# A change to a kernel

A Trainium2 kernel in raw Bass. Each change is traced through the code before it is run; then its result is given, and at the end why.

## The inputs

From the reference program:

~~~python
kernel_name = 'mk_perceiver_d1_seqx_r4_047d55'
~~~

The reference program's inputs, by name, type and shape:

~~~text
x: float32 [2, 64, 512]
ctx_2048: float32 [2, 1024, 512]
mask_BxSxS2_ff0: float32 [2, 64, 1024]
L0_xattn_wq: float32 [512, 512]
L0_xattn_bq: float32 [512]
L0_xattn_wk: float32 [512, 512]
L0_xattn_bk: float32 [512]
L0_xattn_wv: float32 [512, 512]
L0_xattn_bv: float32 [512]
L0_xattn_wo: float32 [512, 512]
L0_xattn_bo: float32 [512]
L0_attn_Wkd: float32 [128, 512]
L0_attn_bkd: float32 [128]
L0_attn_Wqd: float32 [384, 512]
L0_attn_bqd: float32 [384]
L0_attn_Wku: float32 [2048, 128]
L0_attn_bku: float32 [2048]
L0_attn_Wvu: float32 [2048, 128]
L0_attn_bvu: float32 [2048]
L0_attn_Wqu: float32 [2048, 384]
L0_attn_bqu: float32 [2048]
L0_attn_Wkr: float32 [1024, 512]
L0_attn_bkr: float32 [1024]
L0_attn_Wqr: float32 [1024, 384]
L0_attn_bqr: float32 [1024]
L0_attn_Wo: float32 [512, 2048]
L0_attn_bo: float32 [512]
L0_ffn_gate_w: float32 [16, 512]
L0_ffn_gate_b: float32 [16]
L0_ffn_w1_shared: float32 [512, 352]
L0_ffn_w2_shared: float32 [352, 512]
L0_ffn_w3_shared: float32 [512, 352]
L0_ffn_w1_routed: float32 [16, 512, 352]
L0_ffn_w2_routed: float32 [16, 352, 512]
L0_ffn_w3_routed: float32 [16, 512, 352]
~~~

## The kernel

This version passes the check below. Parts that the changes do not touch are left out, as marked.

~~~python
from contextlib import ExitStack
import concourse.bass as bass
from concourse import mybir
F32 = mybir.dt.float32
F32R = mybir.dt.float32r
BF16 = mybir.dt.bfloat16
ALU = mybir.AluOpType
ACT = mybir.ActivationFunctionType
AX = mybir.AxisListType
P = 128
B, S, D = 2, 64, 512
KEYS = 1024
KT = D // P
XH, XD = 16, 32
NPAIR = XH // 2
H, DH, DR = 16, 128, 64
DQ = 384
QT = DQ // P
HG = 4
NE, TOPK, FH = 16, 4, 352
FT = 3
FP = FT * P
CH = 512
ITEM = 2048
RAW = 3
ERAW = 4
QMAX, QEPS = 127.0, 1e-8
ROUND = 1.5 * 2.0 ** 23
NEG = -1e30
X_SCALE = XD ** -0.5
M_SCALE = (DH + DR) ** -0.5
W13 = 2 * KT * FH
W2 = FT * D
def build(nc, a, out):
    ctx = ExitStack()
    with ctx:
        def sb(name, shape, dt=F32):
            return ctx.enter_context(nc.sbuf_tensor(name, shape, dt))
        def sem(name):
            return ctx.enter_context(nc.semaphore(name))
        raw = sb("raw", [P, RAW, ITEM])
        area = sb("area", [P, 17408])
        hl = sb("hl", [P, 2 * (W13 + W2) * 2], F32R)
        kbuf = area[:, 0:4096].rearrange("p (g k) -> p g k", g=4)
        vbuf = [area[:, 4096 * (1 + b):4096 * (2 + b)].rearrange("p (t n) -> p t n", t=8) for b in range(B)]
# ... lines 46 to 51 left out
        EW = W13 + W2
        raws = raw[:, :, :].rearrange("p r n -> p (r n)")
        slots = [area[:, EW * i:EW * (i + 1)] for i in range(3)] + [raws[:, 0:EW]]
        eraw13 = [t[:, 0:W13] for t in slots]
        eraw2 = [t[:, W13:EW] for t in slots]
        qT = area[:, 9216:11264].rearrange("p (h t) -> p h t", h=H)
        kT = area[:, 11264:13312].rearrange("p (h t) -> p h t", h=H)
# ... lines 59 to 61 left out
        def pair(base):
            return [hl[:, base:base + ITEM], hl[:, base + ITEM:base + 2 * ITEM]]
# ... lines 64 to 66 left out
        def halves_of(g, lo_, hi_):
            return [hl[:, (2 * (1 - g) + i) * EW + lo_:(2 * (1 - g) + i) * EW + hi_] for i in range(2)]
        e13 = [halves_of(g, 0, W13) for g in range(2)]
        e2 = [halves_of(g, W13, EW) for g in range(2)]
        x = sb("x", [P, D])
        y = sb("y", [P, D])
# ... lines 73 to 113 left out
        stage = [y[:, :], ob[:, :]]
        h1c = [tmp[:, 0:FH], ob[:, 0:FH]]
        vv = [mask[:, 0:FH], mask[:, 512:512 + FH]]
        h3 = [qd[:, 0:FP], qd[:, 512:512 + FP]]
        hT = [t[:, 0:FT, :] for t in cT]
        proj = [ctx.enter_context(nc.psum_tensor(f"proj{i}", [P, 512], F32)) for i in range(2)]
        sps = ctx.enter_context(nc.psum_tensor("sps", [P, 1024], F32))
        tps = [ctx.enter_context(nc.psum_tensor(f"tps{i}", [P, 512], F32)) for i in range(2)]
        pvp = ctx.enter_context(nc.psum_tensor("pvp", [P, 512], F32))
        misc = ctx.enter_context(nc.psum_tensor("misc", [P, 512], F32))
# ... lines 124 to 126 left out
        wop = tps[0]
        h2p = [sps[:, 0:FH], sps[:, 512:512 + FH]]
        raw_in = [sem(f"raw_in{i}") for i in range(RAW)]
        hi_done, lo_done, hi_dve, lo_pool = sem("hi_done"), sem("lo_done"), sem("hi_by_dve"), sem("lo_by_pool")
# ... lines 131 to 159 left out
        pad_ready, tri_ready, qr_zero = sem("pad_ready"), sem("tri_ready"), sem("qr_zero")
        e13_in = [sem(f"e13_in{g}") for g in range(ERAW)]
        e2_in = [sem(f"e2_in{g}") for g in range(ERAW)]
        f_hi13, f_lo13, f_hi2, f_lo2 = sem("f_hi13"), sem("f_lo13"), sem("f_hi2"), sem("f_lo2")
        f_h1, f_h2, f_h1c, f_v, f_silu, f_h3 = sem("f_h1_mm"), sem("f_h2_mm"), sem("f_h1_copied"), sem("f_product"), sem("f_silu"), sem("f_h3")
        f_t, f_thi, f_tlo, f_out = sem("f_t_mm"), sem("f_t_hi"), sem("f_t_lo"), sem("f_out_mm")
        res_ready, out_done = sem("result_ready"), sem("out_done")
        stream = [(a["wk"], ITEM), (a["ctx"][0], ITEM), (a["wv"], ITEM)] + [(a["ctx"][c], ITEM) for c in (1, 2, 3)]
        N_X = len(stream)
# ... lines 169 to 174 left out
        CTX_Q = [1, 3, 4, 5]
        WD_Q, WKR_Q, WQR_Q, WKU_Q, WVU_Q, WQU_Q, WOM_Q = 6, 7, 9, 11, 12, 13, 17
        HI_DVE, LO_POOL = WOM_Q + 2, (WOM_Q + 1, WOM_Q + 2, WOM_Q + 3)
        def hi_count(q):
            return q + 1 - (q > HI_DVE)
        def split_at(q):
            if q in LO_POOL:
                return lo_pool, LO_POOL.index(q) + 1
            return lo_done, q + 1 - sum(p < q for p in LO_POOL)
# ... lines 184 to 200 left out
        def rows(v):
            return v.partition_broadcast(P)
        def e_of(w, e):
            return w[e] if isinstance(e, int) else w[bass.ds(e, 1)].rearrange("e d n -> (e d) n")
        @block.sync
        def _(sp):
            def item(q):
                if q >= RAW:
                    sp.wait_ge(lo_done, q - RAW + 1)
                sp.dma_start(raw[:, q % RAW, 0:stream[q][1]], stream[q][0]).then_inc(raw_in[q % RAW], 16)
            def expert(s, w1, w3, w2):
                sp.dma_start(eraw13[s][:, 0:KT * FH], w1.rearrange("(p k) n -> p (k n)", k=KT)).then_inc(e13_in[s], 16)
                sp.dma_start(eraw13[s][:, KT * FH:W13], w3.rearrange("(p k) n -> p (k n)", k=KT)).then_inc(e13_in[s], 16)
                sp.dma_start(eraw2[s][:, 0:2 * D].rearrange("p (t n) -> p t n", t=2),
                             w2[0:2 * P, :].rearrange("(t p) n -> p t n", p=P)).then_inc(e2_in[s], 16)
                sp.dma_start(eraw2[s][0:FH - 2 * P, 2 * D:3 * D], w2[2 * P:FH, :]).then_inc(e2_in[s], 16)
            def routed(s, n):
                sp.wait_ge(f_lo13, n - ERAW + 1)
                sp.wait_ge(f_lo2, n - ERAW + 1)
                expert(s, *(e_of(a[w], n - 1) for w in ("w1r", "w3r", "w2r")))
            for k in range(KT):
                for q in range(2):
                    c = slice(k * D, (k + 1) * D)
                    done = raw_in[q] if k == KT - 1 else first_in[KT * q + k]
                    sp.dma_start(raw[:, q, c], stream[q][0][:, c]).then_inc(done, 16)
            sp.dma_start(bkT[:, :], a["bkT"]).then_inc(bk_in, 16)
            sp.dma_start(x[:, :], a["x"]).then_inc(x_in, 16)
            item(2)
            sp.dma_start(wq_raw, a["wq"]).then_inc(wq_in, 16)
            sp.dma_start(bias_b[:, :], rows(a["bv"])).then_inc(bv_in, 16)
            item(3)
            sp.dma_start(bias_a[:, :], rows(a["bq"])).then_inc(bq_in, 16)
            sp.dma_start(wo_raw, a["wo"]).then_inc(wo_in, 16)
            item(4)
            sp.dma_start(mask[0:S, :], a["mask"][0:S, :]).then_inc(mask_in, 16)
            sp.dma_start(mask[S:P, :], a["mask"][0:S, :]).then_inc(mask_in, 16)
            item(5)
            sp.dma_start(hbias[:, :, :], a["hbias"]).then_inc(small_in, 16)
            sp.dma_start(gw[:, :, :], a["gw"]).then_inc(small_in, 16)
            sp.dma_start(gb[:, :], rows(a["gb"])).then_inc(small_in, 16)
            sp.dma_start(rope[:, :, :], a["rope"]).then_inc(small_in, 16)
            for q in range(6, 13):
                item(q)
            sp.wait_ge(pad_ready, 2)
            expert(0, a["w1s"], a["w3s"], a["w2s"])
            for q in range(WQU_Q, WOM_Q + 4):
                item(q)
            expert(1, a["w1r"][0], a["w3r"][0], a["w2r"][0])
            sp.wait_ge(pad_ready, 3)
            expert(2, a["w1r"][1], a["w3r"][1], a["w2r"][1])
            sp.wait_ge(pad_ready, 4)
            expert(3, a["w1r"][2], a["w3r"][2], a["w2r"][2])
            with sp.Fori(0, (NE - ERAW) // 4) as i:
                for j in range(4):
                    routed(j, 4 * i + 4 + j)
            routed(0, NE)
            sp.wait_ge(res_ready, 1)
            sp.dma_start(out, x[:, :]).then_inc(out_done, 16)
            sp.wait_ge(out_done, 16)
        def rotate(nceng, eng, t, b, step, base, done):
            tv = t.rearrange("p (h r) -> p h r", h=H)
            bv = b.rearrange("p (h r) -> p h r", h=H)
            half = DR // 2
            nceng.tensor_tensor(bv[:, :, 0:half], tv[:, :, half:DR],
                                rope[:, 1:2, 0:half].to_broadcast([P, H, half]), ALU.mult).then_inc(step, 1)
            nceng.tensor_tensor(bv[:, :, half:DR], tv[:, :, 0:half],
                                rope[:, 1:2, half:DR].to_broadcast([P, H, half]), ALU.mult).then_inc(step, 1)
            eng.wait_ge(step, base + 2)
            nceng.tensor_tensor(tv, tv, rope[:, 0:1, :].to_broadcast([P, H, DR]), ALU.mult).then_inc(step, 1)
            eng.wait_ge(step, base + 3)
            nceng.tensor_tensor(t, t, b, ALU.add).then_inc(done, 1)
        @block.gpsimd
        def _(gp):
            def inverse_deviation(n):
                gp.wait_ge(stats, n + 1)
                nc.gpsimd.tensor_scalar(small[:, 60:61], mv[:, 1:2], 1e-5, None, ALU.add).then_inc(vareps, 1)
                gp.wait_ge(vareps, n + 1)
                nc.gpsimd.tensor_tensor(small[:, 61:62], small[:, 60:61], power[:, :], ALU.pow).then_inc(rstd, 1)
            nc.gpsimd.memset(power[:, :], -0.5).then_inc(consts, 1)
            nc.gpsimd.memset(identb[:, :], 0.0).then_inc(consts, 1)
            nc.gpsimd.memset(ident[:, :], 0.0).then_inc(consts, 1)
            nc.gpsimd.memset(ones[:, :], 1.0).then_inc(consts, 1)
            gp.wait_ge(consts, 4)
            for m in (identb, ident):
                gp.affine_select(out=m[:, :], in_=m[:, :], compare_op=ALU.not_equal, fill=1.0, base=0,
                                 pattern=[[-1, P]], channel_multiplier=1).then_inc(consts, 1)
            inverse_deviation(0)
            nc.gpsimd.memset(qd[:, :], 0.0).then_inc(consts, 1)
            nc.gpsimd.memset(cmask[:, :], 0.0).then_inc(consts, 1)
            gp.wait_ge(consts, 8)
            gp.affine_select(out=cmask[:, :], in_=cmask[:, :], compare_op=ALU.is_ge, fill=NEG, base=0,
                             pattern=[[-1, P]], channel_multiplier=1).then_inc(consts, 1)
            gp.wait_ge(consts, 9)
            nc.gpsimd.memset(cmask[S:P, 0:S], NEG).then_inc(consts, 1)
            gp.wait_ge(consts, 10)
            gp.wait_ge(q_ready, 1)
            gp.dma_start(bias_a[:, :], rows(a["bo"])).then_inc(bo_in, 16)
            gp.wait_ge(s_red, NPAIR)
            gp.dma_start(mask[0:S, :], a["mask"][S:P, :]).then_inc(mask1_in, 16)
            gp.dma_start(mask[S:P, :], a["mask"][S:P, :]).then_inc(mask1_in, 16)
            gp.wait_ge(v_out, 16)
            gp.dma_start(bias_b[:, :], rows(a["bd"])).then_inc(bd_in, 16)
            gp.wait_ge(x_bias, 1)
            gp.dma_start(bias_a[:, :], rows(a["bom"])).then_inc(bom_in, 16)
            gp.wait_ge(pv_mm, 2 * NPAIR)
            for i in range(2):
                nc.gpsimd.memset(eraw2[i][96:P, 2 * D:3 * D], 0.0).then_inc(pad_ready, 1)
            gp.wait_ge(pad_ready, 2)
            gp.wait_ge(q_mm, 2)
            gp.dma_start(brope[:, 0:1024], rows(a["bkr"])).then_inc(brope_in, 16)
            gp.dma_start(brope[:, 1024:2048], rows(a["bqr"])).then_inc(brope_in, 16)
            inverse_deviation(1)
            gp.wait_ge(krn_r, 2)
            gp.wait_ge(small_in, 64)
            gp.wait_ge(s_mm, 2 * NPAIR)
            rotate(nc.gpsimd, gp, krn, qd[:, 0:1024], ropek_step, 0, kr_roped)
            gp.wait_ge(qrn_r, 2)
            rotate(nc.gpsimd, gp, qrn, qd[:, 1024:2048], ropeq_step, 0, qr_roped)
            gp.wait_ge(qr_roped, 1)
            nc.gpsimd.memset(qd[DR:P, 1024:2048], 0.0).then_inc(qr_zero, 1)
            gp.wait_ge(qr_zero, 1)
            gp.wait_ge(qrT_mm, 2)
            nc.gpsimd.memset(qrn[0:DR, :], 0.0).then_inc(qr_zero2, 1)
            gp.wait_ge(qr_zero2, 1)
            def lo(q, made, count):
                gp.wait_ge(made, count)
                nc.gpsimd.tensor_tensor(where[q][1][:, :], raw[:, q % RAW, :], where[q][0][:, :], ALU.subtract).then_inc(lo_pool, 1)
            lo(LO_POOL[0], hi_done, hi_count(LO_POOL[0]))
            gp.wait_ge(lo_pool, 1)
            gp.wait_ge(ms_mm, 4)
            nc.gpsimd.memset(eraw2[2][96:P, 2 * D:3 * D], 0.0).then_inc(pad_ready, 1)
            gp.wait_ge(pad_ready, 3)
            lo(LO_POOL[1], hi_dve, 1)
            gp.wait_ge(lo_pool, 2)
            lo(LO_POOL[2], hi_done, hi_count(LO_POOL[2]))
            gp.wait_ge(ma_mm, 4)
            gp.wait_ge(lo_pool, 3)
            nc.gpsimd.memset(tri, 1.0).then_inc(tri_ready, 1)
            gp.wait_ge(tri_ready, 1)
            gp.affine_select(out=tri, in_=tri, compare_op=ALU.is_gt, fill=0.0, base=0,
                             pattern=[[1, NE], [-1, NE]], channel_multiplier=0).then_inc(tri_ready, 1)
            gp.wait_ge(*split_at(len(stream) - 1))
            gp.wait_ge(tri_ready, 2)
            nc.gpsimd.memset(eraw2[3][96:P, 2 * D:3 * D], 0.0).then_inc(pad_ready, 1)
            gp.wait_ge(pad_ready, 4)
            inverse_deviation(2)
            def lo2(n, g, s):
                gp.wait_ge(f_hi2, n + 1)
                nc.gpsimd.tensor_tensor(e2[g][1], eraw2[s], e2[g][0], ALU.subtract).then_inc(f_lo2, 1)
            for n in range(3):
                lo2(n, n % 2, n % ERAW)
            with gp.Fori(0, (NE - 4) // 4) as i:
                for j in range(4):
                    lo2(4 * i + 3 + j, (3 + j) % 2, (3 + j) % ERAW)
            for n in (NE - 1, NE):
                lo2(n, n % 2, n % ERAW)
        @block.scalar
        def _(act):
            def copy(o, i):
                return nc.scalar.activation(o, i, ACT.Copy)
            def slot_free(q):
                before = [p for p in range(q) if order[p] == order[q]]
                if before:
                    act.wait_ge(*freed[before[-1]])
            def hi(q):
                w = stream[q][1]
                act.wait_ge(raw_in[q % RAW], 16 * (q // RAW + 1))
                slot_free(q)
                copy(where[q][0][:, 0:w], raw[:, q % RAW, 0:w]).then_inc(hi_done, 1)
            def k_evac(n):
                _, c, g = parts[n]
                act.wait_ge(proj_mm, n + 1)
                nc.scalar.activation(kbuf[:, g, (c % 2) * CH:(c % 2 + 1) * CH], proj[n % 2][:, :], ACT.Identity,
                                     bias=bkT[:, g:g + 1]).then_inc(k_out, 1)
            ks = [n for n, p in enumerate(parts) if p[0] == "K"]
            for k in range(KT):
                for q in range(2):
                    c = slice(k * D, (k + 1) * D)
                    act.wait_ge(raw_in[q] if k == KT - 1 else first_in[KT * q + k], 16)
                    copy(where[q][0][:, c], raw[:, q, c]).then_inc(hi_done if k == KT - 1 else hi_first, 1)
            act.wait_ge(bk_in, 16)
            k_evac(ks[0])
            hi(2)
            k_evac(ks[1])
            k_evac(ks[2])
            k_evac(ks[3])
            hi(3)
            def wT_evac(dst, n):
                for k2 in range(2):
                    act.wait_ge(wT_mm, 2 * n + k2 + 1)
                    copy(dst[:, 2 * k2:2 * k2 + 2, :].rearrange("p k n -> p (k n)"), tps[k2][:, :].bitcast(BF16)).then_inc(wT_ready, 1)
            hi(4)
            for n in ks[4:8]:
                k_evac(n)
            wT_evac(wqT, 0)
            hi(5)
            wT_evac(woT, 1)
            def exp_pair(w):
                act.wait_ge(nm_ready, w + 1)
                s = sbuf[:, w % 3, :]
                nc.scalar.activation(s, s, ACT.Exp, bias=nmax[:, 16 + w:17 + w], accum_out=rsum[:, w:w + 1]).then_inc(e_done, 1)
            def pt_evac(w):
                act.wait_ge(t_mm, 2 * w + 1)
                if w >= 2:
                    act.wait_ge(pv_mm, w - 1)
                copy(ptbuf[:, w % 2, 0:512], tps[0][:, :]).then_inc(pt_a, 1)
            kq = list(ks[8:])
            for u in range(NPAIR):
                exp_pair(u)
                if u:
                    k_evac(kq.pop(0))
                if u >= 2:
                    pt_evac(u - 2)
            k_evac(kq.pop(0))
            pt_evac(NPAIR - 2)
            pt_evac(NPAIR - 1)
            exp_pair(NPAIR)
            for u in range(1, NPAIR):
                w = NPAIR + u
                exp_pair(w)
                pt_evac(w - 1)
                if u in (1, 3, 5, 6):
                    hi(6 + (1, 3, 5, 6).index(u))
            pt_evac(2 * NPAIR - 1)
            def yT_hi(n):
                act.wait_ge(yT_mm, n)
                copy(yT[0][:, :, :].rearrange("p k t -> p (k t)"), misc[:, :]).then_inc(yTh_r, 1)
            yT_hi(1)
            hi(10)
            act.wait_ge(cT_mm, 1)
            copy(cT[0][:, :, :].rearrange("p k t -> p (k t)"), misc[:, :]).then_inc(cTh_r, 1)
            hi(11)
            hi(12)
            hi(13)
            def up_stage(n):
                act.wait_ge(up_mm, n + 1)
                if n >= 2:
                    act.wait_ge(up_t, n - 1)
                copy(stage[n % 2], up_ps[n % 2]).then_inc(up_nat, 1)
            def value_evac(j):
                act.wait_ge(vu_mm, j + 1)
                copy(vm[:, 4 * j:4 * j + 4, :].rearrange("p h d -> p (h d)"), proj[j % 2][:, :]).then_inc(vu_out, 1)
            for j in range(4):
                up_stage(j)
            value_evac(0)
            value_evac(1)
            hi(14)
            value_evac(2)
            value_evac(3)
            hi(15)
            up_stage(4)
            for j in range(2):
                act.wait_ge(krT_mm, j + 1)
                copy(krT[:, 4 * j:4 * j + 4, :].rearrange("p j t -> p (j t)"), proj[j][:, :]).then_inc(krT_r, 1)
            hi(16)
            up_stage(5)
            act.wait_ge(qrT_mm, 2)
            act.wait_ge(qr_zero, 1)
            for j in range(2):
                for e in range(2):
                    rr = slice(DR * e, DR * (e + 1))
                    copy(qrT[e][rr, 4 * j:4 * j + 4, :].rearrange("p j t -> p (j t)"), proj[j][rr, :]).then_inc(qrT_r, 1)
            up_stage(6)
            hi(17)
            def latent_exp(g):
                act.wait_ge(mneg, g + 1)
                for i in range(HG):
                    t = pg[g][:, P * i:P * (i + 1)]
                    nc.scalar.activation(t, t, ACT.Exp, bias=mst[:, 16 + HG * g + i:17 + HG * g + i], scale=M_SCALE,
                                         accum_out=mst[:, 32 + HG * g + i:33 + HG * g + i]).then_inc(me_done, 1)
            def latent_pT(g):
                act.wait_ge(mt_mm, g + 1)
                if g >= 2:
                    act.wait_ge(ma_mm, g - 1)
                copy(ptg[g % 2], ptp[g % 2]).then_inc(mt_r, 1)
            def attn_hi(g):
                act.wait_ge(ma_mm, g + 1)
                for i in range(HG):
                    h = HG * g + i
                    nc.scalar.activation(attnT[0][:, h, :], proj[g % 2][:, P * i:P * (i + 1)], ACT.Identity,
                                         bias=hbias[:, 2, h:h + 1]).then_inc(ma_hi, 1)
# ... lines 482 to 494 left out
            def hi13(n, g, s, turn, half):
                if half == 0:
                    act.wait_ge(e13_in[s], 32 * (turn + 1))
                    if not isinstance(n, int) or n >= 2:
                        act.wait_ge(f_h2, n - 1)
                c = slice(half * KT * FH, (half + 1) * KT * FH)
                copy(e13[g][0][:, c], eraw13[s][:, c]).then_inc(f_hi13, 1)
            def hi2(n, g, s, turn):
                act.wait_ge(e2_in[s], 32 * (turn + 1))
                if not isinstance(n, int) or n >= 2:
                    act.wait_ge(f_out, n - 1)
                copy(e2[g][0], eraw2[s]).then_inc(f_hi2, 1)
            def silu(m, g):
                act.wait_ge(f_v, m)
                nc.scalar.activation(vv[g], vv[g], ACT.Silu).then_inc(f_silu, 1)
            def t_hi(m):
                act.wait_ge(f_t, m + 1)
                copy(hT[0].rearrange("p k t -> p (k t)"), tps[0][:, 0:FP]).then_inc(f_thi, 1)
            def h1_copy(n, g, func=ACT.Copy):
                act.wait_ge(f_h1, n + 1)
                if not isinstance(n, int) or n >= 2:
                    act.wait_ge(f_h3, n - 1)
                nc.scalar.activation(h1c[g], proj[g][:, 0:FH], func).then_inc(f_h1c, 1)
            def step(n, g, s, turn, turn_next, last=False):
                if not isinstance(n, int) or n >= 2:
                    silu(n - 1, 1 - g)
                if not last:
                    hi13(n + 1, 1 - g, (s + 1) % ERAW, turn_next, 0)
                if last:
                    hi2(n, g, s, turn)
                t_hi(n - 1)
                if not last:
                    hi13(n + 1, 1 - g, (s + 1) % ERAW, turn_next, 1)
                h1_copy(n, g)
                if not last:
                    hi2(n, g, s, turn)
# ... lines 531 to 543 left out
            with act.Fori(0, (NE - 4) // 4) as i:
                for j in range(4):
                    step(4 * i + 3 + j, (3 + j) % 2, (3 + j) % ERAW, i if j == 0 else i + 1, i + 1)
            step(NE - 1, 1, 3, 3, 4)
            step(NE, 0, 0, 4, 0, last=True)
# ... lines 549 to 551 left out
        def _(v):
            count = [0]
            def link(ins):
                count[0] += 1
                ins.then_inc(dve, 1)
                v.wait_ge(dve, count[0])
            def lo(q):
                w = stream[q][1]
                dst = where[q]
                v.wait_ge(hi_done, hi_count(q))
                nc.vector.tensor_tensor(dst[1][:, 0:w], raw[:, q % RAW, 0:w], dst[0][:, 0:w], ALU.subtract).then_inc(lo_done, 1)
            def v_evac(n):
                _, c, t = parts[n]
                v.wait_ge(proj_mm, n + 1)
                nc.vector.tensor_tensor(vbuf[c // 2][:, (c % 2) * 4 + t, :], proj[n % 2][:, :], bias_b[:, :],
                                        ALU.add).then_inc(v_out, 1)
            def layer_norm(n):
                link(nc.vector.bn_stats(st[:, 0:6], x[:, :]))
                nc.vector.bn_aggr(mv[:, :], st[:, 0:6]).then_inc(stats, 1)
                normalise(n)
            def normalise(n):
                v.wait_ge(rstd, n + 1)
                nc.vector.tensor_scalar(y[:, :], x[:, :], mv[:, 0:1], small[:, 61:62], ALU.subtract, ALU.mult).then_inc(y_ready, 1)
                v.wait_ge(y_ready, n + 1)
            def scales(src, amax, s, rs):
                if src is not None:
                    link(nc.vector.tensor_reduce(amax, src, AX.X, ALU.max, apply_absolute_value=True))
                link(nc.vector.tensor_scalar(s, amax, 1.0 / QMAX, QEPS, ALU.mult, ALU.max))
                link(nc.vector.reciprocal(rs, s))
            def quantise_rows(src, n):
                scales(src if n == 0 else None, small[:, 32:33], small[:, 33 + n:34 + n], small[:, 35:36])
                link(nc.vector.tensor_scalar(tmp[:, :], src, small[:, 35:36], QMAX, ALU.mult, ALU.min))
                link(nc.vector.tensor_scalar(tmp[:, :], tmp[:, :], -QMAX, ROUND, ALU.max, ALU.add))
                nc.vector.tensor_scalar(xq[:, :], tmp[:, :], ROUND, None, ALU.subtract).then_inc(xq_ready, 1)
            def scale_weights(src, n, loaded):
                v.wait_ge(loaded, 16)
                scales(src, small[:, 16 * n:16 * n + 4], small[:, 16 * n + 4:16 * n + 8], small[:, 16 * n + 8:16 * n + 12])
                for t in range(4):
                    link(nc.vector.tensor_scalar(src[:, t, :], src[:, t, :], small[:, 16 * n + 8 + t:16 * n + 9 + t],
                                                 QMAX, ALU.mult, ALU.min))
            def round_weights(src, dst, done):
                link(nc.vector.tensor_scalar(src, src, -QMAX, ROUND, ALU.max, ALU.add))
                nc.vector.tensor_scalar(dst, src, ROUND, None, ALU.subtract).then_inc(done, 1)
            def scale_row(n):
                for t in range(4):
                    nc.vector.tensor_scalar(dg[:, t, :], ident[:, :], small[:, 16 * n + 4 + t:16 * n + 5 + t], None,
                                            ALU.mult).then_inc(diag, 1)
            def xqT_copy(n):
                v.wait_ge(xqT_mm, n + 1)
                nc.vector.tensor_copy(xqT[:, :], misc[:, 0:256].bitcast(BF16)).then_inc(xqT_ready, 1)
            def take_row(n):
                v.wait_ge(sw_mm, n + 1)
                nc.vector.tensor_copy(swrow[:, :], misc[:, :]).then_inc(sw_row, 1)
            def dequantise(n):
                v.wait_ge(sw_row, n + 1)
                v.wait_ge(q_mm, n + 1)
                link(nc.vector.scalar_tensor_tensor(tmp[:, :], misc[:, :], small[:, 33 + n:34 + n], swrow[:, :], ALU.mult, ALU.mult))
            for k in range(KT):
                for q in range(2):
                    c = slice(k * D, (k + 1) * D)
                    if k == KT - 1:
                        v.wait_ge(hi_done, q + 1)
                    else:
                        v.wait_ge(hi_first, 2 * k + q + 1)
                    nc.vector.tensor_tensor(where[q][1][:, c], raw[:, q, c], where[q][0][:, c],
                                            ALU.subtract).then_inc(lo_done if k == KT - 1 else lo_first, 1)
            v.wait_ge(x_in, 16)
            layer_norm(0)
# ... lines 620 to 647 left out
            for r in range(4):
                rr = slice(XD * r, XD * (r + 1))
                for b in range(B):
                    dst = qdv[rr, b, :, :].rearrange("p (g two) q -> p g two q", two=2)[:, :, r // 2, (r % 2) * S:(r % 2 + 1) * S]
                    nc.vector.tensor_scalar(dst, mv4[rr, :, b, :], X_SCALE, None, ALU.mult).then_inc(qd_ready, 1)
            def reduce_pair(w):
                v.wait_ge(s_mm, w + 1)
                v.wait_ge((mask_in, mask1_in)[w // NPAIR], 32)
                if w >= 3:
                    v.wait_ge(t_mm, 2 * (w - 2))
                nc.vector.tensor_tensor_reduce(sbuf[:, w % 3, :], sps[:, :], mask[:, :], 1.0, -3e38, ALU.add, ALU.max,
                                               accum_out=nmax[:, w:w + 1]).then_inc(s_red, 1)
                v.wait_ge(s_red, w + 1)
                nc.vector.tensor_scalar(nmax[:, 16 + w:17 + w], nmax[:, w:w + 1], -1.0, None, ALU.mult).then_inc(nm_ready, 1)
            def pt_evac(w):
                v.wait_ge(t_mm, 2 * w + 2)
                if w >= 2:
                    v.wait_ge(pv_mm, w - 1)
                nc.vector.tensor_copy(ptbuf[:, w % 2, 512:1024], tps[1][:, :]).then_inc(pt_d, 1)
            def attend_out(b, j0, j1):
                c = slice(b * NPAIR + j0, b * NPAIR + j1)
                r = slice(16 + b * NPAIR + j0, 16 + b * NPAIR + j1)
                v.wait_ge(e_done, b * NPAIR + j1)
                link(nc.vector.reciprocal(rsum[:, r], rsum[:, c]))
# ... lines 672 to 674 left out
                for t in range(2):
                    rr = slice(S * t, S * (t + 1))
                    nc.vector.tensor_tensor(o4[S * b:S * (b + 1), j0:j1, t, :], pv4[rr, j0:j1, t, :],
                                            rsum[rr, r].unsqueeze(2).to_broadcast([S, j1 - j0, XD]),
# ... lines 679 to 719 left out
            def yT_lo(n):
                v.wait_ge(yTh_r, n)
                nc.vector.tensor_tensor(yT[1][:, :, :].rearrange("p k t -> p (k t)"), misc[:, :],
                                        yT[0][:, :, :].rearrange("p k t -> p (k t)"), ALU.subtract).then_inc(yTl_r, 1)
            yT_lo(1)
            v.wait_ge(down_mm, 1)
# ... lines 726 to 729 left out
            nc.vector.tensor_tensor(cT[1][:, :, :].rearrange("p k t -> p (k t)"), misc[:, :],
                                    cT[0][:, :, :].rearrange("p k t -> p (k t)"), ALU.subtract).then_inc(cTl_r, 1)
            v.wait_ge(brope_in, 32)
            for j in range(2):
# ... lines 734 to 739 left out
                nc.vector.tensor_tensor(qrn[:, 512 * j:512 * (j + 1)], sps[:, 512 * j:512 * (j + 1)],
                                        brope[:, 1024 + 512 * j:1024 + 512 * (j + 1)], ALU.add).then_inc(qrn_r, 1)
                if j == 0:
                    lo(12)
            def up_evac(n, dst, which):
                v.wait_ge(up_t, n + 1)
                j = n % 4
                nc.vector.tensor_tensor(dst[:, 4 * j:4 * j + 4, :], tps[n % 2][:, :].rearrange("p (h t) -> p h t", h=4),
                                        hbias[:, which, 4 * j:4 * j + 4].unsqueeze(2).to_broadcast([P, 4, P]),
                                        ALU.add).then_inc(up_out, 1)
            v.wait_ge(small_in, 64)
            up_evac(0, kT, 0)
            up_evac(1, kT, 0)
            lo(13)
            up_evac(2, kT, 0)
            up_evac(3, kT, 0)
            lo(14)
            lo(15)
            v.wait_ge(bom_in, 16)
            nc.vector.tensor_tensor(x[:, :], x[:, :], bias_a[:, :], ALU.add).then_inc(x_bias, 1)
            up_evac(4, qT, 1)
            lo(16)
            up_evac(5, qT, 1)
            v.wait_ge(consts, 10)
            def latent_mask(g):
                v.wait_ge(ms_mm, g + 1)
                for i in range(HG):
                    c = slice(P * i, P * (i + 1))
                    nc.vector.tensor_tensor_reduce(pg[g][:, c], sgp[g][:, c], cmask[:, :], 1.0, -3e38, ALU.add, ALU.max,
                                                   accum_out=mst[:, HG * g + i:HG * g + i + 1]).then_inc(mmax, 1)
                v.wait_ge(mmax, HG * (g + 1))
                nc.vector.tensor_scalar(mst[:, 16 + HG * g:16 + HG * (g + 1)], mst[:, HG * g:HG * (g + 1)], -M_SCALE, None,
                                        ALU.mult).then_inc(mneg, 1)
            def latent_norm(g):
                v.wait_ge(me_done, HG * (g + 1))
                r = mst[:, 32 + HG * g:32 + HG * (g + 1)]
                link(nc.vector.reciprocal(r, r))
                pgv = pg[g].rearrange("p (h k) -> p h k", h=HG)
                nc.vector.tensor_tensor(pgv, pgv, r.unsqueeze(2).to_broadcast([P, HG, P]), ALU.mult).then_inc(mp_r, 1)
            def attn_hi(g):
                v.wait_ge(ma_mm, g + 1)
                nc.vector.tensor_tensor(attnT[0][:, HG * g:HG * (g + 1), :], proj[g % 2][:, :].rearrange("p (h t) -> p h t", h=HG),
                                        hbias[:, 2, HG * g:HG * (g + 1)].unsqueeze(2).to_broadcast([P, HG, P]),
                                        ALU.add).then_inc(ma_hi_dve, 1)
            def attn_lo(g):
                v.wait_ge(*((ma_hi_dve, g // 2 + 1) if g % 2 else (ma_hi, HG * (g // 2 + 1))))
                for i in range(HG):
                    h = HG * g + i
                    nc.vector.scalar_tensor_tensor(attnT[1][:, h, :], proj[g % 2][:, P * i:P * (i + 1)], hbias[:, 2, h:h + 1],
                                                   attnT[0][:, h, :], ALU.add, ALU.subtract).then_inc(ma_lo, 1)
            def lo13(n, g, s, half):
                v.wait_ge(f_hi13, 2 * n + 1 + half)
                c = slice(half * KT * FH, (half + 1) * KT * FH)
                nc.vector.tensor_tensor(e13[g][1][:, c], eraw13[s][:, c], e13[g][0][:, c], ALU.subtract)\
                    .then_inc(f_lo13h if half == 0 else f_lo13, 1)
            latent_mask(0)
            lo(17)
            latent_norm(0)
            up_evac(6, qT, 1)
            latent_mask(1)
            up_evac(7, qT, 1)
            v.wait_ge(raw_in[HI_DVE % RAW], 16 * (HI_DVE // RAW + 1))
            v.wait_ge(*freed[max(p for p in range(HI_DVE) if order[p] == order[HI_DVE])])
            nc.vector.tensor_copy(where[HI_DVE][0][:, :], raw[:, HI_DVE % RAW, :]).then_inc(hi_dve, 1)
            latent_mask(2)
            latent_norm(1)
            attn_lo(0)
            latent_mask(3)
            latent_norm(2)
            latent_norm(3)
            attn_hi(1)
            attn_lo(1)
            attn_lo(2)
            attn_hi(3)
            attn_lo(3)
            lo13(0, 0, 0, 0)
            v.wait_ge(wo_mm, 4)
            v.wait_ge(x_bias, 2)
            link(nc.vector.tensor_tensor(x[:, :], wop[:, :], x[:, :], ALU.add))
            link(nc.vector.bn_stats(st[:, 0:6], x[:, :]))
            nc.vector.bn_aggr(mv[:, :], st[:, 0:6]).then_inc(stats, 1)
            normalise(2)
            lo13(0, 0, 0, 1)
            yT_lo(2)
            nc.vector.tensor_copy(tmp[:, :], misc[:, :]).then_inc(yT32, 1)
            lo13(1, 1, 1, 0)
            def compare():
                v.wait_ge(gate_e, 1)
                link(nc.vector.tensor_scalar(lg[:, 1, :], lg[:, 0, :], 1.0, None, ALU.add))
                link(nc.vector.reciprocal(lg[:, 2, :], lg[:, 1, :]))
                link(nc.vector.tensor_tensor(lg[:, 3, :], lg[:, 2, :], gb[:, :], ALU.add))
                other = lg[:, 3, :].unsqueeze(1).to_broadcast([P, NE, NE])
                own = lg[:, 3, :].unsqueeze(2).to_broadcast([P, NE, NE])
                link(nc.vector.tensor_tensor(rk[:, 0, :, :], other, own, ALU.is_gt))
                link(nc.vector.tensor_tensor(rk[:, 1, :, :], other, own, ALU.is_equal))
                v.wait_ge(tri_ready, 2)
                link(nc.vector.tensor_tensor(rk[:, 1, :, :], rk[:, 1, :, :], tri, ALU.mult))
            def choose():
                link(nc.vector.tensor_tensor(rk[:, 0, :, :], rk[:, 0, :, :], rk[:, 1, :, :], ALU.add))
                link(nc.vector.tensor_reduce(lg[:, 4, :], rk[:, 0, :, :], AX.X, ALU.add))
                link(nc.vector.tensor_scalar(lg[:, 5, :], lg[:, 4, :], float(TOPK), None, ALU.is_lt))
                link(nc.vector.tensor_tensor(lg[:, 4, :], lg[:, 5, :], lg[:, 3, :], ALU.mult))
                link(nc.vector.tensor_reduce(small[:, 52:53], lg[:, 4, :], AX.X, ALU.add))
                link(nc.vector.reciprocal(small[:, 53:54], small[:, 52:53]))
                link(nc.vector.tensor_scalar(probs[:, :], lg[:, 4, :], small[:, 53:54], None, ALU.mult))
            for g in range(2):
                nc.vector.memset(h3[g][:, FH:FP], 0.0).then_inc(padded, 1)
            def product(m, g, out_t, done):
                v.wait_ge(f_h1c, m + 1)
                v.wait_ge(f_h2, m + 1)
                nc.vector.tensor_tensor(out_t, h1c[g], h2p[g], ALU.mult).then_inc(done, 1)
            def weigh(m, g):
                v.wait_ge(f_silu, m)
                if not isinstance(m, int) or m >= 2:
                    v.wait_ge(f_t, m - 1)
                col = probs[:, m - 1:m] if isinstance(m, int) else probs[:, bass.ds(m - 1, 1)]
                nc.vector.tensor_scalar(h3[g][:, 0:FH], vv[g], col, None, ALU.mult).then_inc(f_h3, 1)
            def t_lo(m):
                v.wait_ge(f_thi, m + 1)
                nc.vector.tensor_tensor(hT[1].rearrange("p k t -> p (k t)"), tps[0][:, 0:FP],
                                        hT[0].rearrange("p k t -> p (k t)"), ALU.subtract).then_inc(f_tlo, 1)
            def step(n, g, s):
                lo13(n + 1, 1 - g, (s + 1) % ERAW, 0)
                t_lo(n - 1)
                product(n, g, vv[g], f_v)
                lo13(n + 1, 1 - g, (s + 1) % ERAW, 1)
                weigh(n, g)
            compare()
            v.wait_ge(padded, 2)
            product(0, 0, h3[0][:, 0:FH], f_h3)
            lo13(1, 1, 1, 1)
            choose()
            t_lo(0)
            product(1, 1, vv[1], f_v)
            lo13(2, 0, 2, 0)
            weigh(1, 1)
            lo13(2, 0, 2, 1)
            step(2, 0, 2)
            with v.Fori(0, (NE - 4) // 4) as i:
                for j in range(4):
                    step(4 * i + 3 + j, (3 + j) % 2, (3 + j) % ERAW)
            step(NE - 1, 1, 3)
            t_lo(NE - 1)
            product(NE, 0, vv[0], f_v)
            weigh(NE, 0)
            t_lo(NE)
            v.wait_ge(f_out, NE + 1)
            nc.vector.tensor_tensor(x[:, :], pvp[:, :], x[:, :], ALU.add).then_inc(res_ready, 1)
        @block.tensor
        def _(pe):
            def mm3(o, w, m, start, stop):
                nc.tensor.matmul(o, w[0], m[0], start=start, stop=False)
                nc.tensor.matmul(o, w[1], m[0], start=False, stop=False)
                return nc.tensor.matmul(o, w[0], m[1], start=False, stop=stop)
            def mm3_late_lo(o, ws, ms, turn):
                for k, (w, m) in enumerate(zip(ws, ms)):
                    nc.tensor.matmul(o, w[0], m[0], start=k == 0, stop=False)
                    nc.tensor.matmul(o, w[0], m[1], start=False, stop=False)
                pe.wait_ge(yTl_r, turn)
                for k, (w, m) in enumerate(zip(ws, ms)):
                    last = nc.tensor.matmul(o, w[1], m[0], start=False, stop=k == len(ws) - 1)
                return last
            def split(hl2, f):
                return [f(t) for t in hl2]
            def wait_item(q):
                pe.wait_ge(*split_at(q))
            def ktile(t, k, lo_, hi_, n):
                return t[:, k * n + lo_:k * n + hi_]
            def evacuated(n):
                if n >= 2:
                    m = n - 2
                    if parts[m][0] == "K":
                        pe.wait_ge(k_out, k_before[m])
                    else:
                        pe.wait_ge(v_out, v_before[m])
            def part(n):
                kind, c, j = parts[n]
                slot = where[CTX_Q[c]]
                evacuated(n)
                if n:
                    wait_item(CTX_Q[c])
                if kind == "V":
                    wait_item(2)
                for k in range(KT):
                    if n == 0 and k < KT - 1:
                        pe.wait_ge(lo_first, 2 * (k + 1))
                    elif n == 0:
                        wait_item(1)
                    if kind == "K":
                        w = split(wk_hl, lambda t: ktile(t, k, P * j, P * (j + 1), D))
                        m = split(slot, lambda t: ktile(t, k, 0, CH, CH))
                    else:
                        w = split(slot, lambda t: ktile(t, k, P * j, P * (j + 1), CH))
                        m = split(wv_hl, lambda t: ktile(t, k, 0, D, D))
                    last = mm3(proj[n % 2][:, :], w, m, k == 0, k == KT - 1)
                last.then_inc(proj_mm, 1)
            def keep_warm(bank, n):
                for _ in range(n):
                    nc.tensor.matmul(bank[:, 0:P], ones[:, :], ones[:, :], start=True, stop=True)
            def x_transposes(n):
                pe.wait_ge(xq_ready, n + 1)
                o = misc[:, 0:256].bitcast(BF16)
                for k in range(KT):
                    last = nc.tensor.transpose(o[:, P * k:P * (k + 1)], xq[:, P * k:P * (k + 1)], identb[:, :])
                last.then_inc(xqT_mm, 1)
            def w_transposes(src, n, ready):
                pe.wait_ge(ready, 1)
                if n:
                    pe.wait_ge(wT_ready, 2 * n)
                for k2 in range(2):
                    o = tps[k2][:, :].bitcast(BF16)
                    for k in range(2):
                        for t in range(4):
                            last = nc.tensor.transpose(o[:, D * k + P * t:D * k + P * (t + 1)],
                                                       src[:, t, P * (2 * k2 + k):P * (2 * k2 + k + 1)], identb[:, :])
                    last.then_inc(wT_mm, 1)
            def row_of_scales(n):
                pe.wait_ge(diag, 4 * (n + 1))
                nc.tensor.matmul(misc[:, :], ones[:, :], dg[:, :, :].rearrange("p t n -> p (t n)"), start=True, stop=True).then_inc(sw_mm, 1)
            def integer_product(w, n):
                pe.wait_ge(sw_row, n + 1)
                pe.wait_ge(xqT_ready, n + 1)
                pe.wait_ge(wT_ready, 2 * (n + 1))
                for k in range(KT):
                    last = nc.tensor.matmul(misc[:, :], xqT[:, P * k:P * (k + 1)], w[:, k, :], start=(k == 0), stop=(k == KT - 1))
                last.then_inc(q_mm, 1)
            for n in range(0, 8):
                part(n)
            pe.wait_ge(consts, 6)
            x_transposes(0)
            for n in range(8, 12):
                part(n)
            pe.wait_ge(xqT_ready, 1)
            row_of_scales(0)
            w_transposes(wq_int, 0, wq_q)
            for n in range(12, 14):
                part(n)
            integer_product(wqT, 0)
            for n in range(14, 16):
                part(n)
            pe.wait_ge(q_ready, 1)
            for k in range(4):
                last = nc.tensor.transpose(misc[:, P * k:P * (k + 1)], tmp[:, P * k:P * (k + 1)], ident[:, :])
            last.then_inc(qT_mm, 1)
            w_transposes(wo_int, 1, wo_q)
            def scores(w):
                b, u = w // NPAIR, w % NPAIR
                if w:
                    pe.wait_ge(s_red, w)
                for c in range(2):
                    last = nc.tensor.matmul(sps[:, CH * c:CH * (c + 1)], qdv[:, b, u, :], kbuf[:, u // 2, CH * c:CH * (c + 1)],
                                            start=True, stop=True)
                last.then_inc(s_mm, 1)
            def p_transposes(w):
                pe.wait_ge(e_done, w + 1)
                for c in range(2):
                    if w:
                        pe.wait_ge((pt_a, pt_d)[c], w)
                    for t in range(4):
                        last = nc.tensor.transpose(tps[c][:, P * t:P * (t + 1)],
                                                   sbuf[:, w % 3, CH * c + P * t:CH * c + P * (t + 1)], ident[:, :])
                    last.then_inc(t_mm, 1)
            def values(w):
                b, u = w // NPAIR, w % NPAIR
                if w == NPAIR:
                    pe.wait_ge(o_done, 2)
                pe.wait_ge(pt_a, w + 1)
                for t in range(8):
                    if t == 4:
                        pe.wait_ge(pt_d, w + 1)
                    last = nc.tensor.matmul(pvp[:, 64 * u:64 * (u + 1)], ptbuf[:, w % 2, P * t:P * (t + 1)],
                                            vbuf[b][:, t, 64 * u:64 * (u + 1)], start=(t == 0), stop=(t == 7))
                last.then_inc(pv_mm, 1)
# ... lines 1013 to 1054 left out
            def y_transposes(n):
                pe.wait_ge(y_ready, n + 1)
                yv = y[:, :].rearrange("t (p k) -> t k p", k=KT)
                for k in range(KT):
                    last = nc.tensor.transpose(misc[:, P * k:P * (k + 1)], yv[:, k, :], ident[:, :])
                last.then_inc(yT_mm, 1)
# ... lines 1061 to 1087 left out
            def up_transposes(n):
                pe.wait_ge(up_nat, n + 1)
                if n >= 2:
                    pe.wait_ge(up_out, n - 1)
                for t in range(4):
                    last = nc.tensor.transpose(tps[n % 2][:, P * t:P * (t + 1)], stage[n % 2][:, P * t:P * (t + 1)], ident[:, :])
                last.then_inc(up_t, 1)
# ... lines 1095 to 1112 left out
            def query_up(j):
                q = WQU_Q + j
                wait_item(q)
                pe.wait_ge(up_nat, j + 3)
                for k in range(QT):
                    last = mm3(up_ps[j % 2], split(cT, lambda t: t[:, 1 + k, :]),
                               split(where[q], lambda t: ktile(t, k, 0, 512, 512)), k == 0, k == QT - 1)
                last.then_inc(up_mm, 1)
            def rope_transposes(t4, done):
                for i in range(2):
                    for t in range(4):
                        last = nc.tensor.transpose(proj[i][:, P * t:P * (t + 1)], t4[:, 512 * i + P * t:512 * i + P * (t + 1)], ident[:, :])
                    last.then_inc(done, 1)
# ... lines 1126 to 1136 left out
            def latent_scores(g):
                pe.wait_ge(up_out, 5 + g)
                for i in range(HG):
                    h = HG * g + i
                    o = sgp[g][:, P * i:P * (i + 1)]
                    nc.tensor.matmul(o, qT[:, h, :], kT[:, h, :], start=True, stop=False)
                    last = nc.tensor.matmul(o, qrT[h % 2][:, h // 2, :], krT[:, h // 2, :], start=False, stop=True)
                last.then_inc(ms_mm, 1)
            def latent_transposes(g):
                pe.wait_ge(mp_r, g + 1)
                if g >= 2:
                    pe.wait_ge(mt_r, g - 1)
                for i in range(HG):
                    last = nc.tensor.transpose(ptp[g % 2][:, P * i:P * (i + 1)], pg[g][:, P * i:P * (i + 1)], ident[:, :])
                last.then_inc(mt_mm, 1)
            def latent_values(g):
                pe.wait_ge(mt_r, g + 1)
                if g >= 2:
                    pe.wait_ge(ma_lo, HG * (g - 1))
                for i in range(HG):
                    last = nc.tensor.matmul(proj[g % 2][:, P * i:P * (i + 1)], vm[:, HG * g + i, :], ptg[g % 2][:, P * i:P * (i + 1)],
                                            start=True, stop=True)
                last.then_inc(ma_mm, 1)
            def latent_out(g):
                q = WOM_Q + g
                wait_item(q)
                pe.wait_ge(ma_lo, HG * (g + 1))
                for i in range(HG):
                    h = HG * g + i
                    last = mm3(wop[:, :], split(attnT, lambda t: t[:, h, :]), split(where[q], lambda t: ktile(t, i, 0, D, D)),
                               h == 0, h == H - 1)
                last.then_inc(wo_mm, 1)
# ... lines 1169 to 1194 left out
            def up(n, g, half):
                if half == 0:
                    pe.wait_ge(f_lo13h, n + 1)
                else:
                    pe.wait_ge(f_lo13, n + 1)
                if not isinstance(n, int) or n >= 2:
                    pe.wait_ge(f_h1c if half == 0 else f_h3, n - 1)
                o = proj[g][:, 0:FH] if half == 0 else h2p[g]
                base = half * KT * FH
                for k in range(KT):
                    last = mm3(o, split(yT, lambda t: t[:, k, :]),
                               split(e13[g], lambda t: t[:, base + k * FH:base + (k + 1) * FH]), k == 0, k == KT - 1)
                last.then_inc(f_h1 if half == 0 else f_h2, 1)
            def h_transposes(m, g):
                pe.wait_ge(f_h3, m + 1)
                if not isinstance(m, int) or m >= 1:
                    pe.wait_ge(f_tlo, m)
                for t in range(FT):
                    last = nc.tensor.transpose(tps[0][:, P * t:P * (t + 1)], h3[g][:, P * t:P * (t + 1)], ident[:, :])
                last.then_inc(f_t, 1)
            def down(m, g, start=False, stop=False):
                pe.wait_ge(f_thi, m + 1)
                pe.wait_ge(f_lo2, m + 1)
                for i in range(2):
                    for t in range(FT):
                        nc.tensor.matmul(pvp[:, :], hT[0][:, t, :], e2[g][i][:, D * t:D * (t + 1)],
                                         start=start and i == 0 and t == 0, stop=False)
                pe.wait_ge(f_tlo, m + 1)
                for t in range(FT):
                    last = nc.tensor.matmul(pvp[:, :], hT[1][:, t, :], e2[g][0][:, D * t:D * (t + 1)],
                                            start=False, stop=stop and t == FT - 1)
                last.then_inc(f_out, 1)
            def step(n, g, start=False):
                up(n, g, 0)
                h_transposes(n - 1, 1 - g)
                up(n, g, 1)
                down(n - 1, 1 - g, start=start)
            pe.wait_ge(yTh_r, 2)
            pe.wait_ge(f_lo13h, 1)
            mm3_late_lo(proj[0][:, 0:FH], [split(yT, lambda t: t[:, k, :]) for k in range(KT)],
                        [split(e13[0], lambda t: t[:, k * FH:(k + 1) * FH]) for k in range(KT)], 2).then_inc(f_h1, 1)
            pe.wait_ge(yT32, 1)
            for k in range(KT):
# ... lines 1238 to 1249 left out
def perceiver_block(nc, inputs, out):
    build(nc, inputs, out)
def kernel(**inputs):
# ... lines 1253 to 1258 left out
    def tiles(w, k, j):
        n = w.shape[1] // j
        return f(w.reshape(k, 128, j, n).transpose(2, 1, 0, 3)).reshape(j, 128, k * n)
    def halves(w):
        return f(w.reshape(128, 4, 2, 512).transpose(2, 0, 1, 3)).reshape(2, 128, 2048)
# ... lines 1264 to 1294 left out
    for name, v in arrays.items():
        v = f(v)
        feeds[f"in_{name}"] = v
        aps[name] = nc.dram_tensor(f"in_{name}", v.shape, _mybir.dt.from_np(v.dtype), kind="ExternalInput").ap()
    out = nc.dram_tensor("out", (128, 512), _mybir.dt.float32, kind="ExternalOutput").ap()
# ... lines 1300 to 1303 left out
~~~

## The check

Each version is built for the chip and then run in the instruction-level simulator with its race detector on. The run must end, and the outputs must be finite and agree with the reference within bounds. A version can fail by a data race, a semaphore race, a deadlock, NaN or inf, wrong values, a read of memory that it has not written, or a refusal by the build. The simulator fills memory that was never written with NaN and refuses most reads of bytes that still belong to an earlier tile. The race detector takes semaphore waits and drains, with what follows from them, as order. Queue order serves between TensorE's matmuls and transposes, except in the row-tile case below; on another engine it does not order a compute instruction's write after an earlier compute instruction's read, whatever the distance. It also counts as data races, when nothing orders them, two engines on one PSUM bank and 32-partition quadrant, reads included; two matmuls from different row tiles of one tiling mode into one bank and quadrant; and two Pool instructions in which different Q7 cores both read or both write the same 16 partitions, the cores being counted from each operand's start partition. A wait on an engine's compute instruction covers its earlier compute instructions. Most reads of SBUF or PSUM bytes last written under another tensor's name are refused, padding included.

## Change 1, to the kernel above

~~~diff
--- before.py
+++ after.py
@@ -347,8 +347,13 @@
             def lo2(n, g, s):
                 gp.wait_ge(f_hi2, n + 1)
                 nc.gpsimd.tensor_tensor(e2[g][1], eraw2[s], e2[g][0], ALU.subtract).then_inc(f_lo2, 1)
-            for n in range(3):
-                lo2(n, n % 2, n % ERAW)
+            lo2(0, 0, 0)
+            gp.wait_ge(f_hi13, 4)
+            gp.wait_ge(f_lo13, 1)
+            c = slice(KT * FH, W13)
+            nc.gpsimd.tensor_tensor(e13[1][1][:, c], eraw13[1][:, c], e13[1][0][:, c], ALU.subtract).then_inc(f_lo13, 1)
+            lo2(1, 1, 1)
+            lo2(2, 0, 2)
             with gp.Fori(0, (NE - 4) // 4) as i:
                 for j in range(4):
                     lo2(4 * i + 3 + j, (3 + j) % 2, (3 + j) % ERAW)
@@ -867,13 +872,13 @@
             compare()
             v.wait_ge(padded, 2)
             product(0, 0, h3[0][:, 0:FH], f_h3)
-            lo13(1, 1, 1, 1)
             choose()
             t_lo(0)
+            lo13(2, 0, 2, 0)
             product(1, 1, vv[1], f_v)
-            lo13(2, 0, 2, 0)
+            v.wait_ge(f_lo13, 2)
+            lo13(2, 0, 2, 1)
             weigh(1, 1)
-            lo13(2, 0, 2, 1)
             step(2, 0, 2)
             with v.Fori(0, (NE - 4) // 4) as i:
                 for j in range(4):
~~~

### Trace

1. The diff, hunk by hunk.
   - Pool: the loop `for n in range(3)` becomes `lo2(0,0,0)`, two waits (`f_hi13`≥4, `f_lo13`≥1), a new subtract on `e13[1][1][:, c]`, `eraw13[1][:, c]`, `e13[1][0][:, c]` with `c` = 1408:2816 that increments `f_lo13`, then `lo2(1,1,1)` and `lo2(2,0,2)`.
   - Vector: `lo13(1,1,1,1)` is removed, `lo13(2,0,2,0)` moves before `product(1,1,...)`, a wait `f_lo13`≥2 is added, and `lo13(2,0,2,1)` moves before `weigh(1,1)`.

2. Bytes and legality. EW = 2816+1536 = 4352. `e13[1][1]` starts at `hl` column 4352, so the output is `hl` 5760:7168. The high half is `hl` 1408:2816 and the source is `area` 5760:7168. All three are [128,1408], 4-byte, in SBUF and at partition 0. The surrounding `lo2` uses the same engine and dtypes. `lo2(0)` writes `hl` 15872:17408 and `lo2(1)` writes `hl` 7168:8704, so neither overlaps on Pool, and all start at partition 0, so the cores line up.

3. Are the operands ready for Pool? `hi13` gives two `f_hi13` increments per expert, so 4 means both halves of expert 1. Scalar waited `act.wait_ge(e13_in[s], 32 * (turn + 1))` before its first half, so the DMA is covered too. Both are written under the same tensor names. Closed.

4. Could Pool overwrite `hl` bytes that TensorE still reads as `wom` weights? The old Vector code had passed `v.wait_ge(wo_mm, 4)`. Pool waits `f_lo13`≥1, raised by `lo13(0,0,0,1)`, which Vector issues after that wait. All latent output matmuls are finished. Closed.

5. Two engines now increment `f_lo13`: is that a semaphore race? Value 1 comes from Vector's `lo13(0,0,0,1)`. Pool increments only after seeing 1, giving 2. Vector's next increment is in `lo13(2,0,2,1)`, after `v.wait_ge(f_lo13, 2)`, giving 3. Afterwards Vector alone increments: expert n gives n+1, up to 17. TensorE's `f_lo13`≥n+1 therefore means the same expert as before. The sequence is fixed on every schedule.

6. Slot 1 reload. `routed(1,5)` waits `f_lo13`≥2 and `f_lo2`≥2, then overwrites all of `eraw13[1]`. Pool's read is covered by the 2. Vector's `lo13(1,1,1,0)` reads the first half; previously Vector's own second increment covered it. Pool waited only for `lo13(0,0,0,1)`, which precedes that read, so `f_lo13`≥2 no longer covers it. Does anything else? `lo2(1)` needs `f_hi2`≥2; Scalar's `hi2(1)` in `step(1)` follows `h1_copy(1)`, which waits `f_h1`≥2; TensorE's `up(1,1,0)` raises that after `f_lo13h`≥2, which is `lo13(1,1,1,0)` itself. The `f_lo2` wait restores the order. `routed(0,4)` still needs 1 and 1; `routed(2,6)` needs 3, from Vector, which covers its earlier reads.

7. Reuse of `e13[1]` by expert 3. Scalar's `hi13(3)` waits `f_h2`≥2; `up(1,1,1)` raises it after `f_lo13`≥2, hence after Pool's read and write. Vector's `lo13(3,...)` follows `f_hi13`≥7 and ≥8. Closed.

8. The early `lo13(2,0,2,0)` writes `e13[0][1]` before `product(1)` has waited `f_h2`≥2. Its readers are expert 0's products. It waits `f_hi13`≥5, and `hi13(2)` half 0 waited `f_h2`≥1, the end of expert 0's second product. `lo13(2,0,2,1)` waits 6, from the same queue. Closed.

9. Deadlock? Scalar's `step(1)`: `hi13(2)` half 0, `t_hi(0)`, `hi13(2)` half 1, `h1_copy(1)`, `hi2(1)`; then `silu(1)` opens `step(2)`. Vector: `t_lo(0)`, `lo13(2,..,0)` (5, already issued), `product(1)` (needs `f_h2` 2, hence Pool's increment), wait 2, `lo13(2,..,1)` (6), `weigh(1)` (needs `f_silu`). Pool needs `f_hi2` 1, `f_hi13` 4, `f_lo13` 1. The Scalar lines queuing `hi2(0)` and `hi13(1)` are left out; no printed Scalar wait depends on a Pool `lo2`, and those counts were already needed. `rstd` for `normalise(2)` comes from `inverse_deviation(2)`, before `lo2(0)`. No cycle. In the loop `lo2(3)` onward is unchanged.

10. Removing `f_hi13`≥4 before `choose()` leaves its scratch untouched: `lg[:, 3:6]`, `rk`, `small` and `probs` are Vector's, and `product(0)` still waits on Scalar and TensorE.

11. Forecast: no fault found. The riskiest access is the slot 1 reload against Vector's first-half read, closed by `sp.wait_ge(f_lo2, n - ERAW + 1)` through `h1_copy(1)` and `f_lo13h`. A pass is expected.

Verdict before the run: it passes the check (chance of passing: 91 in 100).

### Result

The version passed the check.

## Why change 1 passed

A near version failed with a semaphore race:

~~~text
SemaphoreRace: Pool (I-309) increments semaphore 220:f_lo13 from 1 to 2 and is not ordered after SP (I-138)'s wait for it >= 1, which can be met by DVE (I-1248) (incremented it to 1) and also by this update: on hardware the wait may pass after either.
~~~

From that version to this one:

~~~diff
--- before.py
+++ after.py
@@ -350,4 +350,5 @@
             lo2(0, 0, 0)
             gp.wait_ge(f_hi13, 4)
+            gp.wait_ge(f_lo13, 1)
             c = slice(KT * FH, W13)
             nc.gpsimd.tensor_tensor(e13[1][1][:, c], eraw13[1][:, c], e13[1][0][:, c], ALU.subtract).then_inc(f_lo13, 1)
~~~

The place that could break most easily is the count on `f_lo13`, which two engines now raise. In the kernel before the change only Vector raised it, in queue order, so value 1 meant expert 0 and value 2 expert 1.

Pool's new subtract for expert 1 ends in `.then_inc(f_lo13, 1)`. Its other waits, `f_hi2`≥1 and `f_hi13`≥4, follow Scalar's copies and do not order it after Vector's `lo13(0, 0, 0, 1)`.

`gp.wait_ge(f_lo13, 1)` does: Pool's update can then only take the count from 1 to 2. Vector's `v.wait_ge(f_lo13, 2)` fixes the other side, so the next update gives 3.

The near version lacks only Pool's wait. Its message says SP's wait for `f_lo13`≥1 "can be met by DVE (I-1248)" and also by Pool's I-309. Likely that SP wait is the one in `routed(0, 4)`, where `n - ERAW + 1` is 1, and I-1248 is `lo13(0, 0, 0, 1)`. On hardware SP could then reload slot 0 while Vector still has to read it (not run).

The rule, for a `≥` wait and increments of 1 as here, is that an increment which a wait did not count must be ordered after that wait or after the increments that the wait counted; the message shows a case ordered after neither; the stated check only lists a semaphore race as a failure.

The trace in hindsight. The forecast was right. Step 5 decided it: it asked whether two engines raising `f_lo13` race, and closed the question with the two waits on either side of Pool's increment. The near run confirms that Pool's wait is needed.

Step 9 has a false sentence: "no printed Scalar wait depends on a Pool `lo2`". For `n` ≥ 2, `hi2` waits `f_out`≥n-1, which TensorE's `down` raises only after `pe.wait_ge(f_lo2, m + 1)`. Its conclusion stands, because `hi2(0)` and `hi13(1)` themselves carry no such wait. Step 10 is loose in calling `small` Vector's, since Pool writes `small[:, 60:62]`, though not the columns that `choose()` uses. The recount agrees: `hl` 5760:7168 for the output, `f_hi13` 4 for expert 1, slot needs of 1, 2 and 3, and a last count of 17.

Steps 6 and 9 rest partly on left-out lines: the calls of Scalar's and TensorE's early steps are not printed, and only their definitions are. The result settles, for the simulator, the doubts about the slot 1 reload and about deadlock. Step 11 names the reload as the riskiest access, while the near run failed at the count that step 5 had closed.

To carry over. When part of a counted job moves to a second engine that raises the same semaphore, check that each increment is ordered after the earlier increments, as by a wait for the count just before it, or after the waits that count only those, so that no waiter's threshold can be met by the wrong one.
